# A change to a kernel

A Trainium2 kernel in Tile for eight cores. Each change is traced through the code before it is run; then its result is given, and at the end why.

## The inputs

From the reference program:

~~~python
kernel_name = 'mk_adaln_d1_jaxref_r4_cf851a'
_drawn_inputs = setup_float32
def setup_float32(seed: int=0):
    np.random.seed(seed)
    _w = jnp.asarray
    def _L0_attn_setup():
        import jax, jax.numpy as jnp
        import numpy as np
        B, SQ, H = (2, 512, 512)
        NH = 16
        HN = H // NH
        key = jax.random.key(0)
        ks = jax.random.split(key, 6)
        query = jax.random.normal(ks[0], (B, SQ, H), dtype=jnp.float32)
        k_in = jax.random.normal(ks[1], (B, SQ, H), dtype=jnp.float32)
        v_in = jax.random.normal(ks[2], (B, SQ, H), dtype=jnp.float32)
        Wqkv = jax.random.normal(ks[3], (3 * H, H), dtype=jnp.float32) * (1.0 / np.sqrt(H))
        Wproj = jax.random.normal(ks[4], (H, H), dtype=jnp.float32) * (1.0 / np.sqrt(H))
        bproj = jnp.zeros((H,), dtype=jnp.float32)
        return {'query': query, 'key': k_in, 'value': v_in, 'Wqkv': Wqkv, 'Wproj': Wproj, 'bproj': bproj}
    _L0_attn_in = _L0_attn_setup()
    def _L0_ffn_setup():
        import jax, jax.numpy as jnp
        import numpy as np
        B, S, D, H = (4, 512, 512, 2048)
        def fwht(x):
            orig_shape = x.shape
            n = orig_shape[-1]
            x = x.reshape(-1, n)
            h = 1
            while h < n:
                xb = x.reshape(-1, n // (2 * h), 2, h)
                a = xb[:, :, 0, :]
                b = xb[:, :, 1, :]
                x = jnp.stack([a + b, a - b], axis=2).reshape(-1, n)
                h *= 2
            scale = jnp.asarray(1.0 / np.sqrt(n), dtype=x.dtype)
            return (x * scale).reshape(orig_shape)
        key = jax.random.key(0)
        kx, k1, k2, k3 = jax.random.split(key, 4)
        x = jax.random.normal(kx, (B, S, D), dtype=jnp.float32)
        W1 = jax.random.normal(k1, (H, D), dtype=jnp.float32) * (1.0 / np.sqrt(D))
        W2 = jax.random.normal(k2, (D, H), dtype=jnp.float32) * (1.0 / np.sqrt(H))
        W3 = jax.random.normal(k3, (H, D), dtype=jnp.float32) * (1.0 / np.sqrt(D))
        return {'x': x, 'W1': W1, 'W2': W2, 'W3': W3}
    _L0_ffn_in = _L0_ffn_setup()
    _L0_c = _w((lambda *s: np.random.randn(*s).astype(np.float32) * 0.05)(2, 512))
    _L0_wmod = _w((lambda *s: np.random.randn(*s).astype(np.float32) * 0.05)(512, 6 * 512) * 512 ** (-0.5))
    _d = {'L0_attn_query': _L0_attn_in['query'], 'L0_attn_key': _L0_attn_in['key'], 'L0_attn_value': _L0_attn_in['value'], 'L0_attn_Wqkv': _L0_attn_in['Wqkv'], 'L0_attn_Wproj': _L0_attn_in['Wproj'], 'L0_attn_bproj': _L0_attn_in['bproj'], 'L0_ffn_W1': _L0_ffn_in['W1'], 'L0_ffn_W2': _L0_ffn_in['W2'], 'L0_ffn_W3': _L0_ffn_in['W3'], 'L0_c': _L0_c, 'L0_wmod': _L0_wmod}
    _x0 = _d['L0_attn_query']
    _d['L0_attn_query'] = jax.random.normal(jax.random.fold_in(jax.random.key(0), 1), (2, 2048, 512), dtype=_x0.dtype)
    del _x0
    return _d
def setup_float32(seed=0):
    import zlib
    import numpy as np
    out = dict(_drawn_inputs(seed))
    spreads = {'L0_attn_bproj': (0.0, 1.191)}
    factors = {'L0_attn_Wqkv': 3.951, 'L0_attn_Wproj': 3.93}
    for name, (base, spread) in spreads.items():
        noise = np.random.default_rng([zlib.crc32(name.encode()), seed]).standard_normal(out[name].shape)
        drawn = base * np.exp(spread * noise) if base else spread * noise
        out[name] = jnp.asarray(drawn.astype(out[name].dtype))
    for name, factor in factors.items():
        out[name] = (out[name] * factor).astype(out[name].dtype)
    return out
def setup_inputs():
    return {k: jnp.asarray(v).astype(jnp.bfloat16) for k, v in setup_float32(0).items()}
~~~

## The kernel

This version passes the check below.

~~~python
import numpy as np
import ml_dtypes
import concourse.bass as bass
import concourse.tile as tile
from concourse import mybir
BF = mybir.dt.bfloat16
F32 = mybir.dt.float32
AF = mybir.ActivationFunctionType
ALU = mybir.AluOpType
ET = mybir.EngineType
GROUPS = [list(range(8))]
NORM = 1.0 / float(np.sqrt(32.0))
SHIFT = 62.0
EPS = 1e-5
def input_shard_spec():
    eight = ("core_a", "core_b", "hbm")
    return {
        "L0_ffn_W1": (eight, None),
        "L0_ffn_W3": (eight, None),
        "L0_ffn_W2": (eight, None),
        "L0_attn_Wproj": (eight, None),
    }
def _hadamard(n):
    h = np.ones((1, 1), np.float32)
    while h.shape[0] < n:
        h = np.block([[h, h], [h, -h]])
    return h
def kernel(tc, ins, outs):
    nc = tc.nc
    out = outs[0]
    x = ins["L0_attn_query"]
    xf = x[:, :, :].rearrange("b t d -> (b t) d")
    wqkv = ins["L0_attn_Wqkv"]
    wmod = ins["L0_wmod"]
    cin = ins["L0_c"]
    ident_d = nc.inline_tensor(np.eye(128, dtype=np.float32).astype(ml_dtypes.bfloat16), "ident_const")
    had_d = nc.inline_tensor(_hadamard(128).astype(ml_dtypes.bfloat16), "had_const")
    pid = nc.partition_id()
    b_own = pid // 4
    half = (pid // 2) % 2
    par = pid % 2
    import contextlib
    with contextlib.ExitStack() as st:
        const = st.enter_context(tc.sbuf_pool(name="const", bufs=1))
        work = st.enter_context(tc.sbuf_pool(name="work", bufs=2))
        ppool = st.enter_context(tc.sbuf_pool(name="ppool", bufs=2))
        psum = st.enter_context(tc.psum_pool(name="psum", bufs=1))
        xb = [const.tile([128, 8, 512], BF, name=f"xb{i}", tag="og", bufs=2) for i in range(2)]
        wm = [const.tile([128, 4, 512], BF, name=f"wm{i}", tag="fw", bufs=2) for i in range(2)]
        wmr = const.tile([128, 4, 256], BF, name="wmr")
        call = const.tile([12, 128], BF, name="call")
        ident = const.tile([128, 128], BF, name="ident")
        had = const.tile([128, 128], BF, name="had")
        bp = const.tile([1, 512], BF, name="bp")
        xr = const.tile([128, 4, 512], BF, name="xr")
        def load_x(j):
            nc.scalar.dma_start(
                out=xb[j // 2][:, 4 * (j % 2) : 4 * (j % 2) + 4, :],
                in_=xf[bass.ds(b_own * 2048 + 512 * j, 512), :].rearrange("(n p) d -> p n d", p=128),
            )
        load_x(0)
        nc.sync.dma_start(out=call[0:4, :], in_=cin[bass.ds(b_own, 1), :].rearrange("b (k p) -> (b k) p", p=128))
        nc.sync.dma_start(out=call[4:12, :], in_=cin[:, :].rearrange("b (k p) -> (b k) p", p=128))
        for i in range(2):
            nc.scalar.dma_start(
                out=wm[i][:], in_=wmod[:, 512 * i : 512 * i + 512].rearrange("(k p) n -> p k n", p=128)
            )
        nc.gpsimd.dma_start(out=ident[:], in_=ident_d[:, :])
        nc.gpsimd.dma_start(out=had[:], in_=had_d[:, :])
        load_x(1)
        load_x(2)
        load_x(3)
        WT = const.tile([128, 4, 4, 96], BF, name="WT")
        base = (half * 8 + par) * 96
        for i in range(4):
            nc.sync.dma_start_transpose(out=WT[:, :, i, :], in_=wqkv[bass.ds(base + 192 * i, 96), :])
        mhalf = const.tile([128, 4], F32, name="mhalf")
        nc.vector.memset(mhalf[:], -0.5)
        Vaug = const.tile([128, 16, 4, 33], BF, name="Vaug")
        nc.vector.memset(Vaug[:, :, :, 32:33], 1.0)
        ones = const.tile([1, 128], BF, name="ones")
        nc.vector.memset(ones[:], 1.0)
        hT = const.tile([128, 16, 4, 128], BF, name="hT")
        mv = const.tile([128, 16, 2], F32, name="mv")
        KT = const.tile([128, 2048], BF, name="KT")
        QT = const.tile([128, 2048], BF, name="QT")
        def ln_chunk(j):
            xc = xb[j // 2][:, 4 * (j % 2) : 4 * (j % 2) + 4, :]
            xn = work.tile([128, 4, 512], BF, name="xn")
            stt = work.tile([128, 4, 6], F32, name="stt")
            for t in range(4):
                n = 4 * j + t
                nc.vector.bn_stats(stt[:, t, :], xc[:, t, :])
                nc.vector.bn_aggr(mv[:, n, :], stt[:, t, :])
            ve = work.tile([128, 4], F32, name="ve")
            rs = work.tile([128, 4], F32, name="rs")
            nc.vector.tensor_scalar(ve[:], mv[:, 4 * j : 4 * j + 4, 1], EPS, None, op0=ALU.add)
            nc.gpsimd.tensor_tensor(rs[:], ve[:], mhalf[:], ALU.pow)
            for t in range(4):
                n = 4 * j + t
                eng = nc.gpsimd if t % 2 else nc.vector
                eng.tensor_scalar(
                    xn[:, t, :], xc[:, t, :], mv[:, n, 0:1], rs[:, t : t + 1], op0=ALU.subtract, op1=ALU.mult
                )
            nc.sync.dma_start_transpose(
                out=hT[:, 4 * j : 4 * j + 4, :, :].rearrange("p t c k -> p (t c) k"),
                in_=xn[:].rearrange("p t d -> p (t d)"),
            )
        th = const.tile([12, 128], F32, name="th")
        nc.scalar.activation(out=th[:], in_=call[:], func=AF.Tanh, scale=0.5)
        sl = const.tile([12, 128], F32, name="sl")
        slb = const.tile([12, 128], BF, name="slb")
        nc.vector.scalar_tensor_tensor(sl[:], th[:], 1.0, call[:], op0=ALU.add, op1=ALU.mult)
        nc.vector.tensor_scalar(slb[:], sl[:], 0.5, None, op0=ALU.mult)
        ps_c = psum.tile([128, 12], BF, name="ps_c", tag="M", bufs=2)
        nc.tensor.transpose(ps_c[:], slb[:], ident[0:12, 0:12])
        sT = const.tile([128, 12], BF, name="sT")
        nc.vector.tensor_copy(sT[:], ps_c[:])
        ps_m = psum.tile([128, 8], F32, name="ps_m", tag="M", bufs=2)
        for m in range(8):
            for k in range(4):
                nc.tensor.matmul(
                    ps_m[:, m : m + 1], wm[m // 4][:, k, 128 * (m % 4) : 128 * (m % 4) + 128], sT[:, k : k + 1], start=(k == 0), stop=(k == 3)
                )
        sa_bf = const.tile([128, 4], BF, name="sa_bf")
        ca1 = const.tile([128, 4], F32, name="ca1")
        nc.vector.tensor_copy(sa_bf[:], ps_m[:, 0:4])
        nc.vector.tensor_scalar(ca1[:], ps_m[:, 4:8], 1.0, None, op0=ALU.add)
        WR = const.tile([128, 4, 3, 128], BF, name="WR")
        for t in range(3):
            nc.gpsimd.tensor_copy(
                WR[:, :, t, :].rearrange("p c (i d) -> p c i d", i=4), WT[:, :, :, 32 * t : 32 * t + 32]
            )
        WS = const.tile([128, 4, 3, 128], BF, name="WS")
        for ch in range(4):
            nc.vector.tensor_scalar(
                WS[:, ch, :, :].rearrange("p a b -> p (a b)"),
                WR[:, ch, :, :].rearrange("p a b -> p (a b)"),
                ca1[:, ch : ch + 1],
                None,
                op0=ALU.mult,
            )
        ps_b = psum.tile([128, 2], F32, name="ps_b", tag="M", bufs=2)
        for o, t in ((0, 0), (1, 2)):
            for ch in range(4):
                nc.tensor.matmul(
                    ps_b[:, o : o + 1], WR[:, ch, t, :], sa_bf[:, ch : ch + 1], start=(ch == 0), stop=(ch == 3)
                )
        qvb = const.tile([128, 2], F32, name="qvb")
        nc.vector.tensor_copy(qvb[:], ps_b[:])
        ln_chunk(0)
        W13s = const.tile([128, 2, 4, 256], BF, name="W13s")
        W2s = const.tile([128, 16, 64], BF, name="W2s")
        Wps = const.tile([128, 4, 64], BF, name="Wps")
        W13 = const.tile([128, 8, 2, 4, 256], BF, name="W13")
        W2g = const.tile([128, 8, 16, 64], BF, name="W2g")
        PM = const.tile([128, 8, 512], BF, name="PM")
        pms = const.tile([128, 512], BF, name="pms")
        ga = const.tile([128, 512], F32, name="ga")
        gb = const.tile([128, 512], F32, name="gb")
        cb1 = const.tile([128, 512], F32, name="cb1")
        sb = const.tile([128, 512], F32, name="sb")
        def broadcast(dst, src, pattern="R p f -> S p R f", stream=None):
            with tc.collective(replica_groups=GROUPS, shared_outs=[dst], sems=1, stream=stream) as cc:
                inc = cc.remote_dma_broadcast_einops(dst, src, remote_sem=cc.sems[0], repeat=pattern)
                cc.wait_inc(cc.sems[0], inc, acquire=[dst])
        def weights_load():
            nc.gpsimd.dma_start(
                out=wmr[:], in_=wmod[:, bass.ds(pid * 256 + 1024, 256)].rearrange("(k p) n -> p k n", p=128)
            )
            nc.gpsimd.dma_start(out=bp[:], in_=ins["L0_attn_bproj"][:].unsqueeze(0))
            for b in range(2):
                nc.gpsimd.dma_start(
                    out=xr[64 * b : 64 * b + 64, :, :],
                    in_=x[b, :, :].rearrange("(J S t) d -> S t J d", J=4, S=8)[bass.ds(pid, 1), :, :, :].rearrange(
                        "s t J d -> (s t) J d"
                    ),
                )
            nc.sync.dma_start_transpose(out=Wps[:], in_=ins["L0_attn_Wproj"][:, :])
            nc.sync.dma_start_transpose(out=W2s[:], in_=ins["L0_ffn_W2"][:, :])
            nc.sync.dma_start_transpose(out=W13s[:, 0], in_=ins["L0_ffn_W1"][:, :])
            nc.sync.dma_start_transpose(out=W13s[:, 1], in_=ins["L0_ffn_W3"][:, :])
        def weights_prep():
            srep = const.tile([128, 4, 2, 64], BF, name="srep")
            for k in range(4):
                nc.gpsimd.tensor_copy(srep[:, k, 0, :], sT[:, 4 + k : 5 + k].to_broadcast([128, 64]))
                nc.gpsimd.tensor_copy(srep[:, k, 1, :], sT[:, 8 + k : 9 + k].to_broadcast([128, 64]))
            ps_r = psum.tile([128, 256], F32, name="ps_r", tag="M", bufs=2)
            for k in range(4):
                nc.tensor.matmul(ps_r[:], srep[:, k, :, :], wmr[:, k, :], start=(k == 0), stop=(k == 3))
            nc.vector.tensor_copy(pms[:, 256:512], ps_r[:])
            nc.gpsimd.tensor_copy(pms[:, 0:256], Wps[:].rearrange("p a b -> p (a b)"))
            cur = W2s
            for s in range(4):
                h = 1 << s
                nxt = const.tile([128, 16, 64], BF if s == 3 else F32, name=f"fw{s}", tag="fw", bufs=2)
                cv = cur[:].rearrange("p (a two h) d -> p a two h d", two=2, h=h)
                nv = nxt[:].rearrange("p (a two h) d -> p a two h d", two=2, h=h)
                for a in range(8 // h):
                    nc.gpsimd.tensor_tensor(nv[:, a, 0], cv[:, a, 0], cv[:, a, 1], ALU.add)
                    nc.gpsimd.tensor_tensor(nv[:, a, 1], cv[:, a, 0], cv[:, a, 1], ALU.subtract)
                cur = nxt
            W2h = const.tile([128, 16, 64], BF, name="W2h")
            for hh in range(2):
                ps_h = psum.tile([128, 8, 64], F32, name="ps_h", tag="M", bufs=2)
                nc.tensor.matmul(ps_h[:], had[:], cur[:, 8 * hh : 8 * hh + 8, :], start=True, stop=True)
                nc.vector.tensor_copy(W2h[:, 8 * hh : 8 * hh + 8, :], ps_h[:])
            broadcast(PM[:], pms[:])
            broadcast(
                W13[:].rearrange("p r a b c -> p r (a b c)"), W13s[:].rearrange("p a b c -> p (a b c)")
            )
            broadcast(W2g[:].rearrange("p r a b -> p r (a b)"), W2h[:].rearrange("p a b -> p (a b)"))
            mods = PM[:, :, 256:512].rearrange("p (m h) f -> p m h f", h=2)
            def guard(dst, m):
                sg = work.tile([128, 512], F32, name="sg", tag="tA")
                d = dst[:].rearrange("p (h f) -> p h f", h=2)
                s_ = sg[:].rearrange("p (h f) -> p h f", h=2)
                nc.vector.tensor_scalar(s_, mods[:, m], 0.0, 0.5, op0=ALU.is_ge, op1=ALU.subtract)
                nc.vector.scalar_tensor_tensor(d, mods[:, m], -1.0, mods[:, m], op0=ALU.mult, op1=ALU.max)
                nc.vector.scalar_tensor_tensor(d, d, 0.25, s_, op0=ALU.max, op1=ALU.mult)
            guard(ga, 0)
            guard(gb, 3)
            nc.gpsimd.tensor_copy(sb[:].rearrange("p (h f) -> p h f", h=2), mods[:, 1])
            nc.gpsimd.tensor_scalar(
                cb1[:].rearrange("p (h f) -> p h f", h=2), mods[:, 2], 1.0, None, op0=ALU.add
            )
        def qkv_chunk(j):
            S = psum.tile([128, 3, 512], F32, name="S3", tag="S3")
            for o, t in ((0, 1), (2, 0)):
                for ch in range(4):
                    nc.tensor.matmul(
                        S[:, o, :],
                        WS[:, ch, t, :],
                        hT[:, 4 * j : 4 * j + 4, ch, :],
                        start=(ch == 0),
                        stop=(ch == 3),
                    )
            for t in range(4):
                for ch in range(4):
                    nc.tensor.matmul(
                        S[:, 1, 128 * t : 128 * t + 128],
                        hT[:, 4 * j + t, ch, :],
                        WS[:, ch, 2, :],
                        start=(ch == 0),
                        stop=(ch == 3),
                    )
            ts = slice(512 * j, 512 * j + 512)
            nc.vector.tensor_copy(KT[:, ts], S[:, 0, :])
            nc.vector.tensor_scalar(QT[:, ts], S[:, 2, :], qvb[:, 0:1], None, op0=ALU.add)
            nc.vector.tensor_copy(
                Vaug[:, 4 * j : 4 * j + 4, :, 0:32], S[:, 1, :].rearrange("p (t h d) -> p t h d", t=4, h=4)
            )
        units = [(qc, ktp, h) for qc in range(8) for ktp in range(8) for h in range(4)]
        groups = []
        i = 0
        while i < len(units):
            n = 3 if len(groups) % 2 == 0 else 2
            groups.append(units[i : i + n])
            i += n
        rstat = const.tile([128, 2, 8], F32, name="rstat")
        nc.vector.memset(rstat[:], 1.0)
        send = [const.tile([128, 8, 64], BF, name=f"send{J}") for J in range(4)]
        recv = [const.tile([128, 8, 64], BF, name=f"recv{J}") for J in range(4)]
        P_tiles = {}
        pv = {}
        def emit_qk(g):
            us = groups[g]
            S = psum.tile([128, len(us), 512], F32, name=f"S{3 - g % 2}", tag=f"S{3 - g % 2}")
            for kk in range(2):
                for u, (qc, ktp, h) in enumerate(us):
                    kt = 2 * ktp + kk
                    nc.tensor.matmul(
                        S[:, u, 256 * kk : 256 * kk + 256],
                        KT[32 * h : 32 * h + 32, 128 * kt : 128 * kt + 128],
                        QT[32 * h : 32 * h + 32, 256 * qc : 256 * qc + 256],
                        start=True,
                        stop=True,
                    )
            P = ppool.tile([128, len(us), 512], BF, name=f"P{3 - g % 2}")
            nc.scalar.activation(out=P[:], in_=S[:], func=AF.Exp, scale=NORM, bias=-SHIFT)
            P_tiles[g] = P
        def emit_pv(g):
            P = P_tiles.pop(g)
            done = None
            for u, (qc, ktp, h) in enumerate(groups[g]):
                if ktp == 0 and h == 0:
                    if done is not None:
                        finish_pv(done)
                    pv[qc] = psum.tile([128, 2, 4, 33], F32, name="PV", tag="PV")
                for kk in range(2):
                    for qb in range(2):
                        kt = 2 * ktp + kk
                        nc.tensor.matmul(
                            pv[qc][:, qb, h, :],
                            P[:, u, 256 * kk + 128 * qb : 256 * kk + 128 * qb + 128],
                            Vaug[:, kt, h, :],
                            start=(kt == 0 and h == 0 and qb == 0),
                            stop=(kt == 15 and h == 3 and qb == 1),
                            skip_group_check=True,
                        )
                if ktp == 7 and h == 3:
                    done = qc
            return done
        norm_ctx = {}
        def finish_pv(qc):
            p = pv.pop(qc)
            rl = work.tile([128, 8], F32, name="rl")
            nc.vector.reciprocal(rl[:], p[:, :, :, 32].rearrange("p a b -> p (a b)"))
            ctx = work.tile([128, 2, 4, 32], BF, name="ctx")
            nc.vector.tensor_tensor(
                ctx[:].rearrange("p a b d -> p (a b) d"),
                p[:, :, :, 0:32].rearrange("p a b d -> p (a b) d"),
                rl[:].unsqueeze(2).to_broadcast([128, 8, 32]),
                ALU.mult,
            )
            nc.vector.tensor_tensor(rstat[:, 0, :], rstat[:, 0, :], rl[:], ALU.max)
            nc.vector.tensor_tensor(rstat[:, 1, :], rstat[:, 1, :], rl[:], ALU.min)
            norm_ctx[qc] = ctx
        def finish_qc(qc):
            if qc in pv:
                finish_pv(qc)
            ctx = norm_ctx.pop(qc)
            pt = psum.tile([128, 256], BF, name="pt", tag="M", bufs=2)
            for qb in range(2):
                nc.tensor.transpose(
                    pt[:, 128 * qb : 128 * qb + 128], ctx[:, qb].rearrange("p h d -> p (h d)"), ident[:]
                )
            J = qc // 2
            nc.vector.tensor_scalar(
                send[J][:, 4 * (qc % 2) : 4 * (qc % 2) + 4, :].rearrange("p s t -> p (s t)"),
                pt[:],
                qvb[:, 1:2],
                None,
                op0=ALU.add,
            )
            if qc % 2 == 1:
                with tc.collective(replica_groups=GROUPS, shared_outs=[recv[J][:]], sems=1) as cc:
                    inc = cc.remote_dma_broadcast_einops(
                        recv[J][:], send[J][:], remote_sem=cc.sems[0], rearrange="R p S f -> S p R f"
                    )
                    cc.wait_inc(cc.sems[0], inc, acquire=[recv[J][:]])
        def ffn(J):
            m0 = psum.tile([128, 512], F32, name="m0", tag="M", bufs=2)
            for ch in range(4):
                nc.tensor.matmul(
                    m0[:],
                    recv[J][:, 2 * ch : 2 * ch + 2, :],
                    PM[:, :, 64 * ch : 64 * ch + 64],
                    start=(ch == 0),
                    stop=False,
                )
            nc.tensor.matmul(m0[:], ones[:], bp[:], start=False, stop=True)
            t0 = work.tile([128, 512], F32, name="t0", tag="tA")
            x2 = work.tile([128, 512], F32, name="x2")
            nc.vector.tensor_tensor(t0[:], m0[:], ga[:], ALU.mult)
            nc.vector.scalar_tensor_tensor(x2[:], t0[:], 2.0, xr[:, J, :], op0=ALU.mult, op1=ALU.add)
            s6 = work.tile([128, 6], F32, name="s6")
            m2 = work.tile([128, 2], F32, name="m2")
            nc.vector.bn_stats(s6[:], x2[:])
            nc.vector.bn_aggr(m2[:], s6[:])
            v2 = work.tile([128, 1], F32, name="v2")
            r2 = work.tile([128, 1], F32, name="r2")
            nc.vector.tensor_scalar(v2[:], m2[:, 1:2], EPS, None, op0=ALU.add)
            nc.gpsimd.tensor_tensor(r2[:], v2[:], mhalf[:, 0:1], ALU.pow)
            t1 = work.tile([128, 512], F32, name="t1", tag="tA")
            h2 = work.tile([128, 512], BF, name="h2")
            nc.vector.scalar_tensor_tensor(t1[:], x2[:], m2[:, 0:1], cb1[:], op0=ALU.subtract, op1=ALU.mult)
            nc.vector.scalar_tensor_tensor(h2[:], t1[:], r2[:], sb[:], op0=ALU.mult, op1=ALU.add)
            yield 3
            mt = psum.tile([128, 4, 128], BF, name="mt", tag="M", bufs=2)
            for ch in range(4):
                nc.tensor.transpose(mt[:, ch, :], h2[:, 128 * ch : 128 * ch + 128], ident[:])
            h2T = work.tile([128, 4, 128], BF, name="h2T")
            nc.vector.tensor_copy(h2T[:], mt[:])
            yield 1
            hid = work.tile([128, 16, 128], BF, name="hid", bufs=1)
            for R in range(8):
                mg = psum.tile([128, 2, 2, 128], F32, name="mg", tag="M", bufs=2)
                for w in range(2):
                    for q in range(2):
                        for ch in range(4):
                            nc.tensor.matmul(
                                mg[:, w, q, :],
                                W13[:, R, w, ch, 128 * q : 128 * q + 128],
                                h2T[:, ch, :],
                                start=(ch == 0),
                                stop=(ch == 3),
                            )
                tt = work.tile([128, 2, 128], F32, name="tt")
                uu = work.tile([128, 2, 128], F32, name="uu")
                nc.scalar.activation(out=tt[:], in_=mg[:, 0], func=AF.Tanh, scale=0.5)
                nc.vector.scalar_tensor_tensor(uu[:], tt[:], 1.0, mg[:, 0], op0=ALU.add, op1=ALU.mult)
                nc.vector.tensor_tensor(hid[:, 2 * R : 2 * R + 2, :], uu[:], mg[:, 1], ALU.mult)
                yield 1
            mo = psum.tile([128, 512], F32, name="mo", tag="M", bufs=2)
            for o in range(16):
                nc.tensor.matmul(mo[:], hid[:, o, :], W2g[:, :, o, :], start=(o == 0), stop=(o == 15))
                if o % 4 == 3 and o < 15:
                    yield 1
            t2 = work.tile([128, 512], F32, name="t2", tag="tA")
            ob = work.tile([128, 512], BF, name="ob")
            nc.vector.tensor_tensor(t2[:], mo[:], gb[:], ALU.mult)
            nc.vector.scalar_tensor_tensor(
                ob[:], t2[:], 1.0 / float(np.sqrt(2048.0)), x2[:], op0=ALU.mult, op1=ALU.add
            )
            g_ = const.tile([128, 8, 512], BF, name="og", tag="og", bufs=2)
            broadcast(g_[:], ob[:], stream="out")
            for b in range(2):
                nc.sync.dma_start(
                    out=out[b, :, :].rearrange("(J R t) d -> J t R d", J=4, R=8)[J],
                    in_=g_[64 * b : 64 * b + 64, :, :],
                )
            yield 1
        with tc.manual_schedule(engines={ET.PE, ET.Activation}):
            weights_load_done = False
            chunks = 0
            fillers = []
            def fill(n):
                while n > 0 and fillers:
                    try:
                        n -= next(fillers[0])
                    except StopIteration:
                        fillers.pop(0)
            LAG = 2
            for g in range(len(groups) + LAG):
                if g < len(groups):
                    need = max(max(2 * u[1] + 1 for u in groups[g]) // 4, max(u[0] for u in groups[g]) // 2)
                    while chunks <= need:
                        if chunks > 0:
                            ln_chunk(chunks)
                        qkv_chunk(chunks)
                        chunks += 1
                        if chunks == 4:
                            weights_load()
                    emit_qk(g)
                if g >= LAG:
                    qc = emit_pv(g - LAG)
                    if qc is not None:
                        finish_qc(qc)
                        if qc == 0:
                            weights_prep()
                        if qc % 2 == 1:
                            fillers.append(ffn(qc // 2))
                            continue
                    fill(1)
            fill(1000)
~~~

## The check

Each version is built for the chip and then run in the instruction-level simulator with its race detector on. The run must end, and the outputs must be finite and agree with the reference within bounds. A version can fail by a data race, a semaphore race, a deadlock, NaN or inf, wrong values, a read of memory that it has not written, or a refusal by the build. The simulator fills memory that was never written with NaN and refuses most reads of bytes that still belong to an earlier tile. Tile gives a tile its slot at its first write; tiles of one tag take their slots in the order in which the code first writes them, while other ready work may be reordered; a deadlock over slots is found when the kernel is built.

## Change 1, to the kernel above

~~~diff
--- before.py
+++ after.py
@@ -45,6 +45,19 @@
         work = st.enter_context(tc.sbuf_pool(name="work", bufs=2))
         ppool = st.enter_context(tc.sbuf_pool(name="ppool", bufs=2))
         psum = st.enter_context(tc.psum_pool(name="psum", bufs=1))
+        mflip = [0]
+        held = [None]
+        pv = {}
+        def mtile(shape, dtype, name, tag=None):
+            if tag is None:
+                if 1 in pv:
+                    tag = "MA"
+                else:
+                    if held[0] is not None:
+                        mflip[0] = 1 - held[0]
+                    tag = ("MA", "MB")[mflip[0]]
+                    mflip[0] ^= 1
+            return psum.tile(shape, dtype, name=name, tag=tag)
         xb = [const.tile([128, 8, 512], BF, name=f"xb{i}", tag="og", bufs=2) for i in range(2)]
         wm = [const.tile([128, 4, 512], BF, name=f"wm{i}", tag="fw", bufs=2) for i in range(2)]
         wmr = const.tile([128, 4, 256], BF, name="wmr")
@@ -53,102 +66,114 @@
         had = const.tile([128, 128], BF, name="had")
         bp = const.tile([1, 512], BF, name="bp")
         xr = const.tile([128, 4, 512], BF, name="xr")
-        def load_x(j):
-            nc.scalar.dma_start(
-                out=xb[j // 2][:, 4 * (j % 2) : 4 * (j % 2) + 4, :],
-                in_=xf[bass.ds(b_own * 2048 + 512 * j, 512), :].rearrange("(n p) d -> p n d", p=128),
-            )
-        load_x(0)
-        nc.sync.dma_start(out=call[0:4, :], in_=cin[bass.ds(b_own, 1), :].rearrange("b (k p) -> (b k) p", p=128))
-        nc.sync.dma_start(out=call[4:12, :], in_=cin[:, :].rearrange("b (k p) -> (b k) p", p=128))
+        def load_x(eng, n0, n):
+            eng.dma_start(
+                out=xb[n0 // 8][:, n0 % 8 : n0 % 8 + n, :],
+                in_=xf[bass.ds(b_own * 2048 + 128 * n0, 128 * n), :].rearrange("(n p) d -> p n d", p=128),
+            )
+        load_x(nc.sync, 0, 2)
+        load_x(nc.scalar, 2, 2)
+        nc.gpsimd.dma_start(out=call[0:4, :], in_=cin[bass.ds(b_own, 1), :].rearrange("b (k p) -> (b k) p", p=128))
+        nc.gpsimd.dma_start(out=call[4:12, :], in_=cin[:, :].rearrange("b (k p) -> (b k) p", p=128))
+        nc.gpsimd.dma_start(out=ident[:], in_=ident_d[:, :])
         for i in range(2):
             nc.scalar.dma_start(
                 out=wm[i][:], in_=wmod[:, 512 * i : 512 * i + 512].rearrange("(k p) n -> p k n", p=128)
             )
-        nc.gpsimd.dma_start(out=ident[:], in_=ident_d[:, :])
-        nc.gpsimd.dma_start(out=had[:], in_=had_d[:, :])
-        load_x(1)
-        load_x(2)
-        load_x(3)
         WT = const.tile([128, 4, 4, 96], BF, name="WT")
         base = (half * 8 + par) * 96
         for i in range(4):
             nc.sync.dma_start_transpose(out=WT[:, :, i, :], in_=wqkv[bass.ds(base + 192 * i, 96), :])
+        load_x(nc.gpsimd, 4, 4)
+        load_x(nc.gpsimd, 8, 4)
+        load_x(nc.gpsimd, 12, 4)
+        nc.gpsimd.dma_start(out=had[:], in_=had_d[:, :])
         mhalf = const.tile([128, 4], F32, name="mhalf")
         nc.vector.memset(mhalf[:], -0.5)
         Vaug = const.tile([128, 16, 4, 33], BF, name="Vaug")
         nc.vector.memset(Vaug[:, :, :, 32:33], 1.0)
         ones = const.tile([1, 128], BF, name="ones")
         nc.vector.memset(ones[:], 1.0)
-        hT = const.tile([128, 16, 4, 128], BF, name="hT")
+        warm = const.tile([128, 512], BF, name="warm")
+        nc.vector.memset(warm[:], 0.0)
+        hT = const.tile([128, 4, 2048], BF, name="hT")
         mv = const.tile([128, 16, 2], F32, name="mv")
         KT = const.tile([128, 2048], BF, name="KT")
         QT = const.tile([128, 2048], BF, name="QT")
+        WR = const.tile([128, 4, 3, 128], BF, name="WR")
+        sT = const.tile([128, 12], BF, name="sT")
+        msc = const.tile([128, 8], F32, name="msc")
+        def pe_warm(n):
+            wt = psum.tile([128, 512], F32, name="wt", tag="PV")
+            for _ in range(n):
+                nc.tensor.matmul(wt[:], warm[:, 0:128], warm[:], start=True, stop=True)
+        xns = {}
         def ln_chunk(j):
             xc = xb[j // 2][:, 4 * (j % 2) : 4 * (j % 2) + 4, :]
             xn = work.tile([128, 4, 512], BF, name="xn")
             stt = work.tile([128, 4, 6], F32, name="stt")
-            for t in range(4):
-                n = 4 * j + t
-                nc.vector.bn_stats(stt[:, t, :], xc[:, t, :])
-                nc.vector.bn_aggr(mv[:, n, :], stt[:, t, :])
             ve = work.tile([128, 4], F32, name="ve")
             rs = work.tile([128, 4], F32, name="rs")
+            for t in range(4):
+                nc.vector.bn_stats(stt[:, t, :], xc[:, t, :])
+                nc.vector.bn_aggr(mv[:, 4 * j + t, :], stt[:, t, :])
             nc.vector.tensor_scalar(ve[:], mv[:, 4 * j : 4 * j + 4, 1], EPS, None, op0=ALU.add)
             nc.gpsimd.tensor_tensor(rs[:], ve[:], mhalf[:], ALU.pow)
             for t in range(4):
                 n = 4 * j + t
-                eng = nc.gpsimd if t % 2 else nc.vector
-                eng.tensor_scalar(
+                nc.vector.tensor_scalar(
                     xn[:, t, :], xc[:, t, :], mv[:, n, 0:1], rs[:, t : t + 1], op0=ALU.subtract, op1=ALU.mult
                 )
-            nc.sync.dma_start_transpose(
-                out=hT[:, 4 * j : 4 * j + 4, :, :].rearrange("p t c k -> p (t c) k"),
-                in_=xn[:].rearrange("p t d -> p (t d)"),
-            )
-        th = const.tile([12, 128], F32, name="th")
-        nc.scalar.activation(out=th[:], in_=call[:], func=AF.Tanh, scale=0.5)
-        sl = const.tile([12, 128], F32, name="sl")
-        slb = const.tile([12, 128], BF, name="slb")
-        nc.vector.scalar_tensor_tensor(sl[:], th[:], 1.0, call[:], op0=ALU.add, op1=ALU.mult)
-        nc.vector.tensor_scalar(slb[:], sl[:], 0.5, None, op0=ALU.mult)
-        ps_c = psum.tile([128, 12], BF, name="ps_c", tag="M", bufs=2)
-        nc.tensor.transpose(ps_c[:], slb[:], ident[0:12, 0:12])
-        sT = const.tile([128, 12], BF, name="sT")
-        nc.vector.tensor_copy(sT[:], ps_c[:])
-        ps_m = psum.tile([128, 8], F32, name="ps_m", tag="M", bufs=2)
-        for m in range(8):
-            for k in range(4):
-                nc.tensor.matmul(
-                    ps_m[:, m : m + 1], wm[m // 4][:, k, 128 * (m % 4) : 128 * (m % 4) + 128], sT[:, k : k + 1], start=(k == 0), stop=(k == 3)
-                )
-        sa_bf = const.tile([128, 4], BF, name="sa_bf")
-        ca1 = const.tile([128, 4], F32, name="ca1")
-        nc.vector.tensor_copy(sa_bf[:], ps_m[:, 0:4])
-        nc.vector.tensor_scalar(ca1[:], ps_m[:, 4:8], 1.0, None, op0=ALU.add)
-        WR = const.tile([128, 4, 3, 128], BF, name="WR")
-        for t in range(3):
-            nc.gpsimd.tensor_copy(
-                WR[:, :, t, :].rearrange("p c (i d) -> p c i d", i=4), WT[:, :, :, 32 * t : 32 * t + 32]
-            )
-        WS = const.tile([128, 4, 3, 128], BF, name="WS")
-        for ch in range(4):
-            nc.vector.tensor_scalar(
-                WS[:, ch, :, :].rearrange("p a b -> p (a b)"),
-                WR[:, ch, :, :].rearrange("p a b -> p (a b)"),
-                ca1[:, ch : ch + 1],
-                None,
-                op0=ALU.mult,
-            )
-        ps_b = psum.tile([128, 2], F32, name="ps_b", tag="M", bufs=2)
-        for o, t in ((0, 0), (1, 2)):
-            for ch in range(4):
-                nc.tensor.matmul(
-                    ps_b[:, o : o + 1], WR[:, ch, t, :], sa_bf[:, ch : ch + 1], start=(ch == 0), stop=(ch == 3)
-                )
-        qvb = const.tile([128, 2], F32, name="qvb")
-        nc.vector.tensor_copy(qvb[:], ps_b[:])
-        ln_chunk(0)
+            xns[j] = xn
+        def h_chunk(j, tags, engs):
+            xn = xns.pop(j)
+            for c2 in range(2):
+                T = mtile([128, 2, 512], BF, "T", tag=tags[c2])
+                for c in range(2):
+                    ch = 2 * c2 + c
+                    for t in range(4):
+                        nc.tensor.transpose(
+                            T[:, c, 128 * t : 128 * t + 128], xn[:, t, 128 * ch : 128 * ch + 128], ident[:]
+                        )
+                    o = hT[:, ch, 512 * j : 512 * j + 512]
+                    if engs[ch] == "a":
+                        nc.scalar.activation(
+                            out=o, in_=T[:, c, :], func=AF.Identity, scale=msc[:, 4 + ch : 5 + ch], bias=msc[:, ch : ch + 1]
+                        )
+                    else:
+                        nc.vector.tensor_scalar(
+                            o, T[:, c, :], msc[:, 4 + ch : 5 + ch], msc[:, ch : ch + 1], op0=ALU.mult, op1=ALU.add
+                        )
+        def mod_own():
+            th = const.tile([12, 128], F32, name="th")
+            nc.scalar.activation(out=th[:], in_=call[:], func=AF.Tanh, scale=0.5)
+            sl = const.tile([12, 128], F32, name="sl")
+            slb = const.tile([12, 128], BF, name="slb")
+            nc.vector.scalar_tensor_tensor(sl[:], th[:], 1.0, call[:], op0=ALU.add, op1=ALU.mult)
+            nc.vector.tensor_scalar(slb[:], sl[:], 0.5, None, op0=ALU.mult)
+            ps_c = mtile([128, 12], BF, "ps_c", tag="MA")
+            nc.tensor.transpose(ps_c[:], slb[:], ident[0:12, 0:12])
+            nc.vector.tensor_copy(sT[:], ps_c[:])
+            ps_m = mtile([128, 8], F32, "ps_m", tag="MB")
+            for m in range(8):
+                for k in range(4):
+                    nc.tensor.matmul(
+                        ps_m[:, m : m + 1],
+                        wm[m // 4][:, k, 128 * (m % 4) : 128 * (m % 4) + 128],
+                        sT[:, k : k + 1],
+                        start=(k == 0),
+                        stop=(k == 3),
+                    )
+            nc.vector.tensor_copy(msc[:, 0:4], ps_m[:, 0:4])
+            nc.vector.tensor_scalar(msc[:, 4:8], ps_m[:, 4:8], 1.0, None, op0=ALU.add)
+        def reorder_w():
+            for t, eng in ((1, nc.scalar), (0, nc.gpsimd), (2, nc.scalar)):
+                o = WR[:, :, t, :].rearrange("p c (i d) -> p c i d", i=4)
+                i = WT[:, :, :, 32 * t : 32 * t + 32]
+                if eng is nc.scalar:
+                    eng.copy(o, i)
+                else:
+                    eng.tensor_copy(o, i)
         W13s = const.tile([128, 2, 4, 256], BF, name="W13s")
         W2s = const.tile([128, 16, 64], BF, name="W2s")
         Wps = const.tile([128, 4, 64], BF, name="Wps")
@@ -180,12 +205,13 @@
             nc.sync.dma_start_transpose(out=W2s[:], in_=ins["L0_ffn_W2"][:, :])
             nc.sync.dma_start_transpose(out=W13s[:, 0], in_=ins["L0_ffn_W1"][:, :])
             nc.sync.dma_start_transpose(out=W13s[:, 1], in_=ins["L0_ffn_W3"][:, :])
+        W2h = const.tile([128, 16, 64], BF, name="W2h")
         def weights_prep():
             srep = const.tile([128, 4, 2, 64], BF, name="srep")
             for k in range(4):
                 nc.gpsimd.tensor_copy(srep[:, k, 0, :], sT[:, 4 + k : 5 + k].to_broadcast([128, 64]))
                 nc.gpsimd.tensor_copy(srep[:, k, 1, :], sT[:, 8 + k : 9 + k].to_broadcast([128, 64]))
-            ps_r = psum.tile([128, 256], F32, name="ps_r", tag="M", bufs=2)
+            ps_r = mtile([128, 256], F32, "ps_r", tag="MA")
             for k in range(4):
                 nc.tensor.matmul(ps_r[:], srep[:, k, :, :], wmr[:, k, :], start=(k == 0), stop=(k == 3))
             nc.vector.tensor_copy(pms[:, 256:512], ps_r[:])
@@ -196,13 +222,11 @@
                 nxt = const.tile([128, 16, 64], BF if s == 3 else F32, name=f"fw{s}", tag="fw", bufs=2)
                 cv = cur[:].rearrange("p (a two h) d -> p a two h d", two=2, h=h)
                 nv = nxt[:].rearrange("p (a two h) d -> p a two h d", two=2, h=h)
-                for a in range(8 // h):
-                    nc.gpsimd.tensor_tensor(nv[:, a, 0], cv[:, a, 0], cv[:, a, 1], ALU.add)
-                    nc.gpsimd.tensor_tensor(nv[:, a, 1], cv[:, a, 0], cv[:, a, 1], ALU.subtract)
+                nc.gpsimd.tensor_tensor(nv[:, :, 0], cv[:, :, 0], cv[:, :, 1], ALU.add)
+                nc.gpsimd.tensor_tensor(nv[:, :, 1], cv[:, :, 0], cv[:, :, 1], ALU.subtract)
                 cur = nxt
-            W2h = const.tile([128, 16, 64], BF, name="W2h")
             for hh in range(2):
-                ps_h = psum.tile([128, 8, 64], F32, name="ps_h", tag="M", bufs=2)
+                ps_h = mtile([128, 8, 64], F32, "ps_h", tag="MA")
                 nc.tensor.matmul(ps_h[:], had[:], cur[:, 8 * hh : 8 * hh + 8, :], start=True, stop=True)
                 nc.vector.tensor_copy(W2h[:, 8 * hh : 8 * hh + 8, :], ps_h[:])
             broadcast(PM[:], pms[:])
@@ -224,33 +248,41 @@
             nc.gpsimd.tensor_scalar(
                 cb1[:].rearrange("p (h f) -> p h f", h=2), mods[:, 2], 1.0, None, op0=ALU.add
             )
-        def qkv_chunk(j):
-            S = psum.tile([128, 3, 512], F32, name="S3", tag="S3")
-            for o, t in ((0, 1), (2, 0)):
+        def proj_t(t, j, dst):
+            for ch in range(4):
+                nc.tensor.matmul(
+                    dst, WR[:, ch, t, :], hT[:, ch, 512 * j : 512 * j + 512], start=(ch == 0), stop=(ch == 3)
+                )
+        def k_chunk(j, dst, eng=None):
+            proj_t(1, j, dst)
+            if eng == "a":
+                nc.scalar.copy(KT[:, 512 * j : 512 * j + 512], dst)
+            else:
+                nc.vector.tensor_copy(KT[:, 512 * j : 512 * j + 512], dst)
+        def q_chunk(j, dst, eng=None):
+            proj_t(0, j, dst)
+            nc.vector.tensor_copy(QT[:, 512 * j : 512 * j + 512], dst)
+        def v_chunk(j, dst, eng=None):
+            for t in range(4):
+                n = 4 * j + t
                 for ch in range(4):
                     nc.tensor.matmul(
-                        S[:, o, :],
-                        WS[:, ch, t, :],
-                        hT[:, 4 * j : 4 * j + 4, ch, :],
+                        dst[:, 128 * t : 128 * t + 128],
+                        hT[:, ch, 128 * n : 128 * n + 128],
+                        WR[:, ch, 2, :],
                         start=(ch == 0),
                         stop=(ch == 3),
                     )
-            for t in range(4):
-                for ch in range(4):
-                    nc.tensor.matmul(
-                        S[:, 1, 128 * t : 128 * t + 128],
-                        hT[:, 4 * j + t, ch, :],
-                        WS[:, ch, 2, :],
-                        start=(ch == 0),
-                        stop=(ch == 3),
-                    )
-            ts = slice(512 * j, 512 * j + 512)
-            nc.vector.tensor_copy(KT[:, ts], S[:, 0, :])
-            nc.vector.tensor_scalar(QT[:, ts], S[:, 2, :], qvb[:, 0:1], None, op0=ALU.add)
-            nc.vector.tensor_copy(
-                Vaug[:, 4 * j : 4 * j + 4, :, 0:32], S[:, 1, :].rearrange("p (t h d) -> p t h d", t=4, h=4)
-            )
-        units = [(qc, ktp, h) for qc in range(8) for ktp in range(8) for h in range(4)]
+            o = Vaug[:, 4 * j : 4 * j + 4, :, 0:32]
+            i = dst.rearrange("p (t h d) -> p t h d", t=4, h=4)
+            if eng == "a":
+                nc.scalar.copy(o, i)
+            else:
+                nc.vector.tensor_copy(o, i)
+        units = [
+            (qc, ktp, h) for j in range(4) for qc in range(2) for ktp in (2 * j, 2 * j + 1) for h in range(4)
+        ]
+        units += [(qc, ktp, h) for qc in range(2, 8) for ktp in range(8) for h in range(4)]
         groups = []
         i = 0
         while i < len(units):
@@ -262,7 +294,6 @@
         send = [const.tile([128, 8, 64], BF, name=f"send{J}") for J in range(4)]
         recv = [const.tile([128, 8, 64], BF, name=f"recv{J}") for J in range(4)]
         P_tiles = {}
-        pv = {}
         def emit_qk(g):
             us = groups[g]
             S = psum.tile([128, len(us), 512], F32, name=f"S{3 - g % 2}", tag=f"S{3 - g % 2}")
@@ -281,12 +312,10 @@
             P_tiles[g] = P
         def emit_pv(g):
             P = P_tiles.pop(g)
-            done = None
+            done = []
             for u, (qc, ktp, h) in enumerate(groups[g]):
                 if ktp == 0 and h == 0:
-                    if done is not None:
-                        finish_pv(done)
-                    pv[qc] = psum.tile([128, 2, 4, 33], F32, name="PV", tag="PV")
+                    pv[qc] = psum.tile([128, 2, 4, 33], F32, name="PV", tag="MB" if qc == 1 else "PV")
                 for kk in range(2):
                     for qb in range(2):
                         kt = 2 * ktp + kk
@@ -299,7 +328,8 @@
                             skip_group_check=True,
                         )
                 if ktp == 7 and h == 3:
-                    done = qc
+                    finish_pv(qc)
+                    done.append(qc)
             return done
         norm_ctx = {}
         def finish_pv(qc):
@@ -317,21 +347,15 @@
             nc.vector.tensor_tensor(rstat[:, 1, :], rstat[:, 1, :], rl[:], ALU.min)
             norm_ctx[qc] = ctx
         def finish_qc(qc):
-            if qc in pv:
-                finish_pv(qc)
             ctx = norm_ctx.pop(qc)
-            pt = psum.tile([128, 256], BF, name="pt", tag="M", bufs=2)
+            pt = mtile([128, 256], BF, "pt")
             for qb in range(2):
                 nc.tensor.transpose(
                     pt[:, 128 * qb : 128 * qb + 128], ctx[:, qb].rearrange("p h d -> p (h d)"), ident[:]
                 )
             J = qc // 2
-            nc.vector.tensor_scalar(
-                send[J][:, 4 * (qc % 2) : 4 * (qc % 2) + 4, :].rearrange("p s t -> p (s t)"),
-                pt[:],
-                qvb[:, 1:2],
-                None,
-                op0=ALU.add,
+            nc.vector.tensor_copy(
+                send[J][:, 4 * (qc % 2) : 4 * (qc % 2) + 4, :].rearrange("p s t -> p (s t)"), pt[:]
             )
             if qc % 2 == 1:
                 with tc.collective(replica_groups=GROUPS, shared_outs=[recv[J][:]], sems=1) as cc:
@@ -340,7 +364,7 @@
                     )
                     cc.wait_inc(cc.sems[0], inc, acquire=[recv[J][:]])
         def ffn(J):
-            m0 = psum.tile([128, 512], F32, name="m0", tag="M", bufs=2)
+            m0 = mtile([128, 512], F32, "m0")
             for ch in range(4):
                 nc.tensor.matmul(
                     m0[:],
@@ -366,37 +390,45 @@
             h2 = work.tile([128, 512], BF, name="h2")
             nc.vector.scalar_tensor_tensor(t1[:], x2[:], m2[:, 0:1], cb1[:], op0=ALU.subtract, op1=ALU.mult)
             nc.vector.scalar_tensor_tensor(h2[:], t1[:], r2[:], sb[:], op0=ALU.mult, op1=ALU.add)
-            yield 3
-            mt = psum.tile([128, 4, 128], BF, name="mt", tag="M", bufs=2)
+            yield ("wait", 5)
+            mt = mtile([128, 4, 128], BF, "mt")
             for ch in range(4):
                 nc.tensor.transpose(mt[:, ch, :], h2[:, 128 * ch : 128 * ch + 128], ident[:])
             h2T = work.tile([128, 4, 128], BF, name="h2T")
             nc.vector.tensor_copy(h2T[:], mt[:])
-            yield 1
+            yield ("wait", 1)
             hid = work.tile([128, 16, 128], BF, name="hid", bufs=1)
-            for R in range(8):
-                mg = psum.tile([128, 2, 2, 128], F32, name="mg", tag="M", bufs=2)
+            for i in range(4):
                 for w in range(2):
-                    for q in range(2):
+                    dst = mtile([128, 4, 128], F32, ("mg", "mu")[w])
+                    held[0] = 1 - mflip[0]
+                    for q in range(4):
                         for ch in range(4):
                             nc.tensor.matmul(
-                                mg[:, w, q, :],
-                                W13[:, R, w, ch, 128 * q : 128 * q + 128],
+                                dst[:, q, :],
+                                W13[:, 2 * i + q // 2, w, ch, 128 * (q % 2) : 128 * (q % 2) + 128],
                                 h2T[:, ch, :],
                                 start=(ch == 0),
                                 stop=(ch == 3),
                             )
-                tt = work.tile([128, 2, 128], F32, name="tt")
-                uu = work.tile([128, 2, 128], F32, name="uu")
-                nc.scalar.activation(out=tt[:], in_=mg[:, 0], func=AF.Tanh, scale=0.5)
-                nc.vector.scalar_tensor_tensor(uu[:], tt[:], 1.0, mg[:, 0], op0=ALU.add, op1=ALU.mult)
-                nc.vector.tensor_tensor(hid[:, 2 * R : 2 * R + 2, :], uu[:], mg[:, 1], ALU.mult)
-                yield 1
-            mo = psum.tile([128, 512], F32, name="mo", tag="M", bufs=2)
+                        if q < 3:
+                            yield ("pe", 230)
+                    held[0] = None
+                    if w == 0:
+                        tt = work.tile([128, 4, 128], F32, name="tt", bufs=1)
+                        uu = work.tile([128, 4, 128], F32, name="uu", bufs=1)
+                        nc.scalar.activation(out=tt[:], in_=dst[:], func=AF.Tanh, scale=0.5)
+                        nc.vector.scalar_tensor_tensor(uu[:], tt[:], 1.0, dst[:], op0=ALU.add, op1=ALU.mult)
+                nc.vector.tensor_tensor(hid[:, 4 * i : 4 * i + 4, :], uu[:], dst[:], ALU.mult)
+                yield ("pe", 460)
+            yield ("wait", 1)
+            mo = mtile([128, 512], F32, "mo")
+            held[0] = 1 - mflip[0]
             for o in range(16):
                 nc.tensor.matmul(mo[:], hid[:, o, :], W2g[:, :, o, :], start=(o == 0), stop=(o == 15))
-                if o % 4 == 3 and o < 15:
-                    yield 1
+                if o < 15:
+                    yield ("pe", 220)
+            held[0] = None
             t2 = work.tile([128, 512], F32, name="t2", tag="tA")
             ob = work.tile([128, 512], BF, name="ob")
             nc.vector.tensor_tensor(t2[:], mo[:], gb[:], ALU.mult)
@@ -410,37 +442,71 @@
                     out=out[b, :, :].rearrange("(J R t) d -> J t R d", J=4, R=8)[J],
                     in_=g_[64 * b : 64 * b + 64, :, :],
                 )
-            yield 1
+            yield ("pe", 0)
         with tc.manual_schedule(engines={ET.PE, ET.Activation}):
-            weights_load_done = False
-            chunks = 0
             fillers = []
-            def fill(n):
-                while n > 0 and fillers:
+            events = []
+            credit = [0.0]
+            blocked = [0]
+            def fill(slot, budget):
+                credit[0] = min(credit[0] + budget, budget)
+                while fillers and credit[0] > 0 and slot >= blocked[0]:
                     try:
-                        n -= next(fillers[0])
+                        kind, v = next(fillers[0])
                     except StopIteration:
                         fillers.pop(0)
+                        continue
+                    if kind == "wait":
+                        blocked[0] = slot + v
+                    else:
+                        credit[0] -= v
+            def q_filler(j):
+                q_chunk(j, mtile([128, 512], F32, "mq")[:])
+                yield ("pe", 900)
+            def start_ffn(J):
+                fillers.append(ffn(J))
+            ln_chunk(0)
+            pe_warm(12)
+            mod_own()
+            reorder_w()
+            h_chunk(0, ("MA", "MB"), "avav")
+            ln_chunk(1)
+            S = psum.tile([128, 2, 512], F32, name="S2", tag="S2")
+            k_chunk(0, S[:, 0, :], "a")
+            q_chunk(0, S[:, 1, :])
+            v_chunk(0, psum.tile([128, 3, 512], F32, name="S3", tag="S3")[:, 0, :], "a")
+            weights_load()
+            chunks = 1
             LAG = 2
             for g in range(len(groups) + LAG):
                 if g < len(groups):
-                    need = max(max(2 * u[1] + 1 for u in groups[g]) // 4, max(u[0] for u in groups[g]) // 2)
+                    need = max(2 * u[1] + 1 for u in groups[g]) // 4
                     while chunks <= need:
-                        if chunks > 0:
-                            ln_chunk(chunks)
-                        qkv_chunk(chunks)
+                        j = chunks
+                        if j > 1:
+                            ln_chunk(j)
+                        h_chunk(j, ("MA", "MA"), "vvvv")
+                        k_chunk(j, mtile([128, 512], F32, "mk", tag="MA")[:])
+                        v_chunk(j, mtile([128, 512], F32, "mvv", tag="MA")[:])
                         chunks += 1
                         if chunks == 4:
-                            weights_load()
+                            fillers.append(q_filler(1))
+                            weights_prep()
                     emit_qk(g)
                 if g >= LAG:
-                    qc = emit_pv(g - LAG)
-                    if qc is not None:
-                        finish_qc(qc)
-                        if qc == 0:
-                            weights_prep()
+                    for qc in emit_pv(g - LAG):
+                        events.append((g + 2, finish_qc, qc))
                         if qc % 2 == 1:
-                            fillers.append(ffn(qc // 2))
-                            continue
-                    fill(1)
-            fill(1000)
+                            events.append((g + 5, start_ffn, qc // 2))
+                        if qc in (2, 4):
+                            fillers.insert(0, q_filler(qc // 2 + 1))
+                for e in [e for e in events if e[0] <= g]:
+                    events.remove(e)
+                    e[1](e[2])
+                fill(g, 560)
+            for e in events:
+                e[1](e[2])
+            blocked[0] = 0
+            while fillers:
+                blocked[0] = 0
+                fill(1, 1e9)
~~~

### Trace

1. The hunks, in order:
- `mtile` gives PSUM tags MA/MB, with `mflip` and `held`; `pv` moves up.
- Loads of `xb` are split over the sync, scalar and gpsimd queues; `call` moves to gpsimd.
- New `warm` and `msc`; `hT` becomes [128,4,2048]; `pe_warm` uses tag PV.
- `ln_chunk` loses its DMA transpose; `h_chunk` transposes on PE and applies the modulation.
- `mod_own` and `reorder_w` replace the prologue; `WS`, `ca1`, `qvb` are gone.
- `weights_prep`: MA tiles, merged FWHT operations, and `W2h` hoisted.
- `k_chunk`, `q_chunk`, `v_chunk` replace `qkv_chunk`; `units` is reordered.
- `pv[1]` takes MB; `finish_pv` is called inline; `send` loses its bias.
- `ffn` uses 4-wide `mg`/`mu`, holds its bank and yields tuples; the driver has events, credit and `blocked`.

2. PSUM total: MA 1, MB 1, PV 1, S2 2 and S3 3 banks make 8. `T` is [128,2,512] bf16, 2048 bytes, one bank; `mg` is 4*128*4 = 2048 bytes. It fits exactly. SBUF: `warm` adds 1 KiB and `WS` removes 3 KiB; `tt`/`uu` double in size with half the buffers. No growth.

3. Loads. `load_x(nc.sync,0,2)` writes `xb[0][:,0:2]`, the scalar one `[2:4]`, the gpsimd ones `xb[0][:,4:8]`, `xb[1][:,0:4]`, `xb[1][:,4:8]`. All 16 row blocks are covered, with 256- or 512-row sources. `had` and `ident` are still loaded before their readers in the text.

4. Does the arithmetic still match? Before, `WS` held W*(1+scale), with biases from `qvb` on Q and on the context, and none on K. Now `hT` = xn*(1+scale)+shift, from `msc[:,4:8]` and `msc[:,0:4]`, so Q and V carry the shift themselves. K now has it too, adding q·b to every score of one query, which softmax cancels. Could it disturb `SHIFT`? `L0_c` has spread 0.05 and `L0_wmod` about 0.0022, so the shift is around 0.001; the addition is negligible. Dropping `qvb` from `send` is consistent with V carrying its bias.

5. `h_chunk(0, ("MA","MB"), "avav")`: ScalarE reads `T[:,0]` and VectorE reads `T[:,1]` in one bank, while PE writes c=1. The Trainium skill's PSUM page says two engines on one bank and quadrant at once raise a collision, even for reads. These are accesses to one tile, and Tile serialises same-bank pairs from two engines within a tensor. The order is PE c=0, ACT, PE c=1, DVE, which has no cycle. Operands: output dtype equals input for the transposes, bf16 PSUM reads are legal, every run is 128 elements (even), and scale and bias are fp32 [128,1] columns.

6. Prologue on PE: `pe_warm` writes `wt` in PV from `warm`, memset to 0.0; 12 full-bank matmuls, nobody reads them, and PV is next written by `pv[0]`, on PE too. Then `ps_c` (MA), `ps_m` (MB), T (MA), T (MB); each predecessor's copies to `sT`, `msc` or `hT` precede in text. `k_chunk(0)` and `q_chunk(0)` use separate banks of S2, `v_chunk(0)` bank 0 of S3. `emit_qk(0)` takes S3 after the ACT copy to `Vaug`. `WR` t=1 and t=2 come from ACT, t=0 from GpSimd; all three are written before use.

7. Is QT ready? Units 0-63 use only qc 0 and 1, columns 0-511, written by `q_chunk(0)`. K for j=1 is needed from unit 16, and `need` runs its chunk before `emit_qk`. Unit 48 lies in group 19, so at g=19 `chunks` becomes 4 and `q_filler(1)` is queued; `fill(19,560)` runs it with `blocked` 0. qc 2 begins at unit 64 in group 25. Unit 95 is in group 38, so `q_filler(2)` is inserted at g=40, needed at group 51 (unit 128). `ffn(0)` started at g=32 and its wait blocks until 37; later waits are one slot, so the filler runs in time. `q_filler(3)` is inserted at g=65 (unit 159, group 63), needed by group 76 (unit 192); `ffn(1)` started at 57 and blocks until 62. It too is early enough.

8. Can MB collide with `pv[1]`? Unit 8 is in group 3, so it is created at g=5 and popped at unit 63, group 25, g=27. In between every tile is on MA: the explicit tags, `q_filler(1)` at 19, and `finish_qc(0)` at 26 by `1 in pv`. PV holds `pv[0]` until unit 55; `pv[2]` first writes at unit 64, after `finish_pv(0)`. Later qcs finish inline before the next allocation. `start` occurs only at kt=0, h=0, qb=0; it clears the bank's bits, so the remaining regions' first matmuls overwrite. Interleaved qc 0 and 1 have different banks.

9. `ctx` and `rl` have 2 buffers. `finish_pv(0)` is at g=24 with its event at 26; `finish_pv(1)` at 27 with its event at 29; the next is at g=40. Two suffice. P tiles remain two per tag at lag 2.

10. `held` in `ffn`: take `mflip`=0. `mg` gets MA, `mflip`=1, `held`=1-1=0. A `pt` in a yield sets `mflip`=1, takes MB, leaves 0; another again takes MB. After release `mu` may get MA; `mg`'s Tanh and `uu` reads are already emitted, so the slot frees. With no intruder `mu` gets MB, `held`=1. `mo` behaves the same. `ffn(0)` starts at 32, after `pv[1]` is gone, so the non-flipping branch never corrupts `held`. Only `fillers[0]` advances; an inserted `q_filler` uses the other bank.

11. `hid`: R = 2i+q//2 and column half q%2 give index 4i+q, matching the old 2R+q. The product reads `dst` as `mu`, since w=1 ran last. Group starts within a bank are sequential, each q finishing before the next `start`.

12. `weights_prep` now at g=19: `wmr`, `W2s`, `bp` come from `weights_load`, called before the loop. PE waits on GpSimd's FWHT, which needs `wm`'s slots (read long before in `ps_m`), so no circular wait. The merged FWHT writes the same pairs with three free dims. Collectives keep one order on every core; `PM` and `W13` arrive before `ffn(0)` in text.

13. Tail: 103 groups, last g 104. `finish_qc(7)` and `start_ffn(3)` remain in `events` in that order. The final loop resets `blocked` each pass, and a wait only ends one inner pass. All four outputs are emitted.

14. No fault follows from the steps. The riskiest new access is the reuse of MB by `pv[1]` across 22 slots beside the rotating tags; `if 1 in pv: tag = "MA"` closes it. The shared T bank rests on Tile's same-bank ordering. The forecast is a pass, with residual doubt about builder details for the new operands.

Verdict before the run: it passes the check (chance of passing: 86 in 100).

### Result

The version passed the check.

## Why change 1 passed

A near version deadlocked:

~~~text
concourse.bass_interp.DeadlockException: Deadlock detected!
Tile pt_1047 (needed by I-1048, InstMatmult from kernel.py::347) is waiting for a slot of tag 'MB' of pool 'psum' (bufs=1); all of that tag's slots are held by PV_414.
If the tiles on a line above must be live at the same time, raise bufs= for their tag or give some of them another tag.
Core 0, ins I-1049, InstMatmult from kernel.py::347 deadlocked waiting for instruction I-1048, InstMatmult from kernel.py::347 to start in instruction I-1049
Core 0, ins I-1050, InstTensorCopy from kernel.py::351 deadlocked waiting for instruction I-1048, InstMatmult from kernel.py::347 to complete in instruction I-1050
[cut]
~~~

From that version to this one (the hunks that bear on the fault; 2 others are left out):

~~~diff
--- before.py
+++ after.py
@@ -47,8 +47,15 @@
         psum = st.enter_context(tc.psum_pool(name="psum", bufs=1))
         mflip = [0]
+        held = [None]
+        pv = {}
         def mtile(shape, dtype, name, tag=None):
             if tag is None:
-                tag = ("MA", "MB")[mflip[0]]
-                mflip[0] ^= 1
+                if 1 in pv:
+                    tag = "MA"
+                else:
+                    if held[0] is not None:
+                        mflip[0] = 1 - held[0]
+                    tag = ("MA", "MB")[mflip[0]]
+                    mflip[0] ^= 1
             return psum.tile(shape, dtype, name=name, tag=tag)
         xb = [const.tile([128, 8, 512], BF, name=f"xb{i}", tag="og", bufs=2) for i in range(2)]
@@ -288,5 +295,4 @@
         recv = [const.tile([128, 8, 64], BF, name=f"recv{J}") for J in range(4)]
         P_tiles = {}
-        pv = {}
         def emit_qk(g):
             us = groups[g]
@@ -480,4 +491,5 @@
                         chunks += 1
                         if chunks == 4:
+                            fillers.append(q_filler(1))
                             weights_prep()
                     emit_qk(g)
@@ -487,8 +499,6 @@
                         if qc % 2 == 1:
                             events.append((g + 5, start_ffn, qc // 2))
-                            if qc < 7:
-                                fillers.append(q_filler(qc // 2 + 1)) if qc > 1 else None
-                        if qc == 0:
-                            fillers.append(q_filler(1))
+                        if qc in (2, 4):
+                            fillers.insert(0, q_filler(qc // 2 + 1))
                 for e in [e for e in events if e[0] <= g]:
                     events.remove(e)
~~~

The riskiest place is `tag="MB" if qc == 1 else "PV"`: the accumulator of qc 1 occupies the only MB slot from unit 8 (group 3, g=5) until `finish_pv(1)` after unit 63 (group 25, g=27). Unit 55 ends qc 0 at g=24, so `events.append((g + 2, finish_qc, qc))` writes a `pt` at g=26, inside that span.

`if 1 in pv: tag = "MA"` keeps it right: while `pv[1]` is live, every untagged tile goes to MA and the flip does not turn. Moving `pv = {}` above `mtile` decides nothing, because `mtile` looks `pv` up when it is called, and every call comes from the driver, after either place of that line.

In the near version `mtile` alternated blindly. `if qc == 0: fillers.append(q_filler(1))` queued the filler at g=24; its `mq` took MA and turned the flip, so the next untagged tile, the `pt` of qc 0, took MB. The message says so: `pt_1047` waits for tag 'MB', held by `PV_414`, and only qc 1 places a PV tile there. PE is under `tc.manual_schedule`, so the transposes of g=26 stand ahead of the g=27 matmuls that finish qc 1, and the slot cannot come free.

The earlier append at `chunks == 4` (g=19) would not cure this alone: `mq` would still turn the flip first. The deciding rule comes from the message and the code: bufs=1, one holder. The near version failed in the build and gave no program.

The trace in hindsight. The forecast was right. Step 8 decided it: MB is held from g=5 to g=27, and `q_filler(1)` at 19 and `finish_qc(0)` at 26 go to MA; the near version's message confirms that this was the live risk.

Step 7 is false where it says "`ffn(1)` started at 57 and blocks until 62". It is only queued at 57, behind `ffn(0)`; by the printed costs `ffn(0)` ends in `fill(58, 560)`, where `ffn(1)` first advances and sets `blocked` to 63. `q_filler(3)` at g=65 is still in time for group 76, so the conclusion stands.

The pass settles the open doubt of step 14 about builder details, for the build and the simulator; a chip run is not run.

To carry over. When an accumulator is parked in one slot of a rotating pair of single-buffer PSUM tags, list every untagged tile written between its first write and its last read, and check that none can rotate onto that slot ahead of the matmuls that finish it.
